# A change to a kernel

A Trainium2 kernel in Tile for eight cores. Each change is traced through the code before it is run; then its result is given, and at the end why.

## The inputs

From the reference program:

~~~python
kernel_name = 'mk_decoder_preln_d1_seqx_r8_921ffb'
~~~

The reference program's inputs, by name, type and shape, before any split over the cores:

~~~text
x: bfloat16 [16, 256, 128]
ctx_1024: bfloat16 [16, 1601, 128]
L0_attn_Wq: bfloat16 [128, 128]
L0_attn_bq: bfloat16 [128]
L0_attn_Wk: bfloat16 [128, 128]
L0_attn_bk: bfloat16 [128]
L0_attn_Wv: bfloat16 [128, 128]
L0_attn_bv: bfloat16 [128]
L0_attn_Wo: bfloat16 [128, 128]
L0_attn_bo: bfloat16 [128]
L0_xattn_prefix_k: bfloat16 [10, 128]
L0_xattn_prefix_v: bfloat16 [10, 128]
L0_ffn_wg: bfloat16 [64, 128]
L0_ffn_shared_w1: bfloat16 [768, 128]
L0_ffn_shared_w2: bfloat16 [128, 384]
L0_ffn_expert_w1: bfloat16 [64, 768, 128]
L0_ffn_expert_w2: bfloat16 [64, 128, 384]
~~~

## The kernel

This version passes the check below.

~~~python
from contextlib import ExitStack
import numpy as np
import ml_dtypes
from concourse import mybir
import concourse.bass as bass
from concourse.kernels.custom_comms.mesh import (
    tile_mesh_allgather_device,
    tile_mesh_alltoall_device,
)
BF = mybir.dt.bfloat16
F16 = mybir.dt.float16
F32 = mybir.dt.float32
I16 = mybir.dt.int16
I32 = mybir.dt.int32
ALU = mybir.AluOpType
ACT = mybir.ActivationFunctionType
AX = mybir.AxisListType
RG = [list(range(8))]
SHARD = ("core_a", "core_b", "hbm")
CAP = 160
def input_shard_spec():
    return {
        "x": (SHARD, None, None),
        "ctx_1024": (SHARD, None, None),
        "L0_ffn_expert_w1": (SHARD, None, None),
        "L0_ffn_expert_w2": (SHARD, None, None),
    }
def _consts():
    P = np.arange(128)
    ident = np.eye(128)
    upper = (P[:, None] <= P[None, :]).astype(np.float32)
    e, t = P // 32, P % 32
    same = e[:, None] == e[None, :]
    strict = (same & (t[:, None] < t[None, :])).astype(np.float32)
    incl = (same & (t[:, None] <= t[None, :])).astype(np.float32)
    causal = np.where(P[None, :] <= P[:, None], 0.0, -1e30)
    ones = np.ones((128, 128))
    tile128 = (t * 128.0 + 256.0)[:, None]
    cb = np.concatenate([ident, causal, ones, upper, strict, incl, tile128, tile128], 1)
    inv = 1.0 / 10000.0 ** (np.arange(0, 128, 2, dtype=np.float32) / 128)
    fr = np.repeat(np.arange(256, dtype=np.float32)[:, None] * inv[None], 2, -1)
    cos, sin = np.cos(fr).T, np.sin(fr).T
    sin = sin * np.where(P % 2 == 0, -1.0, 1.0)[:, None]
    ch = np.concatenate([cos, sin], 1)
    s = np.tile(P[:, None], (1, 5)).astype(np.float32)
    s[:, 4] = 128 + P % 32
    cf = np.concatenate([s, (e * 160.0)[:, None], (e[:, None] == np.arange(4)[None, :]) * 1.0], 1)
    return cb.astype(ml_dtypes.bfloat16), ch.astype(np.float16), cf.astype(np.float32)
def kernel(tc, ins, outs):
    E = mybir.EngineType
    with tc.manual_schedule(engines={E.DVE, E.PE, E.Activation}):
        _kernel(tc, ins, outs)
def _kernel(tc, ins, outs):
    E = mybir.EngineType
    nc = tc.nc
    out = outs[0]
    g = lambda n: ins["L0_" + n]
    x, ctx = ins["x"], ins["ctx_1024"]
    cb_np, ch_np, cf_np = _consts()
    cb_d = nc.inline_tensor(cb_np, name="cb_const")
    ch_d = nc.inline_tensor(ch_np, name="ch_const")
    cf_d = nc.inline_tensor(cf_np, name="cf_const")
    xall = nc.dram_tensor("xall", [4352, 192], F16)
    nc.scalar.preload_act_table_set("natural_log_exp_and_others")
    pid = nc.vector.partition_id()
    es = ExitStack()
    per = es.enter_context(tc.sbuf_pool(name="per", bufs=1))
    pre_cm = tc.sbuf_pool(name="pre", bufs=1)
    pre = pre_cm.__enter__()
    sp, aq, pq = nc.sync.dma_start, nc.scalar.dma_start, nc.gpsimd.dma_start
    V, S, T = nc.vector, nc.scalar, nc.tensor
    eps = per.tile([128, 1], F32, name="eps")
    scr = per.tile([128, 1], F32, name="scr")
    ident16 = per.tile([128, 128], F16, name="ident16")
    xb = per.tile([128, 2, 2, 128], BF, name="xb")
    ch = per.tile([128, 512], F16, name="ch")
    cb = per.tile([128, cb_np.shape[1]], BF, name="cb")
    cf = per.tile([128, cf_np.shape[1]], F32, name="cf")
    wq = per.tile([128, 4, 128], BF, name="wqkvo")
    wsw = per.tile([128, 2, 128], BF, name="wsw")
    bc = per.tile([128, 8], BF, name="bc")
    bcf = per.tile([128, 4], F32, name="bcf")
    bor = per.tile([1, 128], BF, name="bor")
    zrow = per.tile([1, 192], F16, name="zrow")
    va = [pre.tile([128, 13, 129], BF, name=f"va{b}") for b in range(2)]
    kl = [pre.tile([128, 128], BF, name=f"kl{b}") for b in range(2)]
    wgn = pre.tile([64, 128], BF, name="wgn")
    w1n = per.tile([128, 9, 2, 3, 128], BF, name="w1n")
    w2n = per.tile([128, 9, 384], BF, name="w2n")
    V.memset(eps[:], 1e-5)
    for b in range(2):
        V.memset(va[b][:, :, 128:129], 1.0)
    nc.gpsimd.memset(ident16[:], 0.0)
    nc.gpsimd.affine_select(
        out=ident16[:], in_=ident16[:], compare_op=ALU.not_equal, fill=1.0, base=0, pattern=[[-1, 128]], channel_multiplier=1)
    sp(out=xb[:, 0], in_=x[0, :, :].rearrange("(t p) c -> p t c", p=128))
    aq(out=wq[:, 0, :], in_=g("attn_Wq")[:, :])
    aq(out=wq[:, 1, :], in_=g("attn_Wk")[:, :])
    sp(out=xb[:, 1], in_=x[1, :, :].rearrange("(t p) c -> p t c", p=128))
    col = lambda n: g(n)[:].rearrange("(p o) -> p o", o=1)
    for i, n in enumerate(["attn_bq", "attn_bk"]):
        pq(out=bc[:, i : i + 1], in_=col(n))
        src = g(n)[:].rearrange("(p two) -> two p", two=2)
        dst = bc[:, 2 + i : 3 + i].rearrange("(p two) o -> two p o", two=2)
        for j in range(2):
            pq(out=dst[j], in_=src[1 - j].rearrange("(p o) -> p o", o=1))
    sp(out=ch[:], in_=ch_d[:, :])
    aq(out=wq[:, 2, :], in_=g("attn_Wv")[:, :])
    sp(out=cb[:], in_=cb_d[:, :])
    aq(out=wq[:, 3, :], in_=g("attn_Wo")[:, :])
    pq(out=bc[:, 4:5], in_=col("attn_bv"))
    pq(out=bor[:], in_=g("attn_bo")[:].rearrange("(o p) -> o p", o=1))
    for b in range(2):
        sp(out=va[b][0:65, 12, 0:128], in_=ctx[b, 1536:1601, :])
        sp(out=kl[b][0:65, :], in_=ctx[b, 1536:1601, :])
    for b in range(2):
        sp(out=va[b][:, 0:12, 0:128], in_=ctx[b, 0:1536, :].rearrange("(p j) c -> p j c", j=12))
        pq(out=kl[b][65:75, :], in_=g("xattn_prefix_k")[:, :])
        pq(out=va[b][65:75, 12, 0:128], in_=g("xattn_prefix_v")[:, :])
    sp(out=wgn[:], in_=g("ffn_wg")[:, :])
    sp(out=cf[:], in_=cf_d[:, :])
    sp(out=w1n[:, 8], in_=g("ffn_shared_w1")[:, :].rearrange("(a p f) h -> p a f h", a=2, p=128))
    sp(out=w2n[:, 8], in_=g("ffn_shared_w2")[:, :])
    for e in (0, 2, 4, 6, 1, 3, 5, 7):
        sp(out=w1n[:, e], in_=g("ffn_expert_w1")[e, :, :].rearrange("(a p f) h -> p a f h", a=2, p=128))
        if e == 0:
            sp(out=w2n[:, 0:8], in_=g("ffn_expert_w2")[:, :, :].rearrange("e h f -> h e f"))
    cosT, sinT = ch[:, 0:256], ch[:, 256:512]
    ident, causal, ones, upper, strict, incl = (cb[:, i * 128 : i * 128 + 128] for i in range(6))
    tile128 = cb[:, 768:770]
    s_k = lambda k: cf[:, k : k + 1]
    off160 = cf[:, 5:6]
    sel4 = cf[:, 6:10]
    M = per.tile([128, 2, 129], BF, name="M")
    iota_t = per.tile([128, 4096], I16, name="iota_t")
    iota_j = per.tile([128, 640], I16, name="iota_j")
    nc.gpsimd.memset(zrow[:], 0.0)
    pq(out=xall[128:129, :], in_=zrow[:])
    ps1_cm = tc.psum_pool(name="ps1", bufs=1)
    ps = ps1_cm.__enter__()
    NB = dict(S=3, B=2, C=1, T=2)
    def bk(tag, shape, dt=F32, name="bk"):
        return ps.tile(shape, dt, name=name, tag=tag, bufs=NB[tag])
    class Norm:
        def __init__(self, src, dst, name):
            n = len(src)
            self.src, self.dst, self.n = src, dst, n
            self.st = per.tile([128, n, 6], F32, name=name + "st")
            self.mv = per.tile([128, n, 2], F32, name=name + "mv")
            self.rs = per.tile([128, 2, n], F32, name=name + "rs")
        def stats(self, t):
            V.bn_stats(self.st[:, t, :], self.src[t])
            V.bn_aggr(self.mv[:, t, :], self.st[:, t, :])
        def rstd(self):
            S.activation(self.rs[:, 0, :], self.mv[:, :, 1], ACT.Ln, bias=eps[:])
            S.activation(self.rs[:, 1, :], self.rs[:, 0, :], ACT.Exp, scale=-0.5)
        def apply(self, t):
            V.tensor_scalar(
                out=self.dst[t], in0=self.src[t], scalar1=self.mv[:, t, 0:1], scalar2=self.rs[:, 1, t : t + 1],
                op0=ALU.subtract, op1=ALU.mult)
        def front(self):
            for t in range(self.n):
                V.bn_stats(self.st[:, t, :], self.src[t])
            for t in range(self.n):
                V.bn_aggr(self.mv[:, t, :], self.st[:, t, :])
            self.rstd()
        def back(self):
            for t in range(self.n):
                self.apply(t)
    kT = [pre.tile([128, 13 * 128], BF, name=f"kT{b}") for b in range(2)]
    wT = per.tile([128, 81 * 128], BF, name="wT")
    eidx = [8, 0, 2, 4, 6, 1, 3, 5, 7]
    w1T = lambda e, i: wT[:, (eidx.index(e) * 9 + i) * 128 : (eidx.index(e) * 9 + i + 1) * 128]
    w2T = lambda e, f: w1T(e, 6 + f)
    blocks = []
    for b in range(2):
        for j in range(13):
            if j < 12:
                blocks.append((kT[b], j * 128, va[b][:, j, 0:128], 128))
            else:
                blocks.append((kT[b], j * 128, kl[b][0:75, :], 75))
    for n, e in enumerate(eidx):
        for i in range(9):
            src = w1n[:, e, i // 3, i % 3, :] if i < 6 else w2n[:, e, :].rearrange("h (p f) -> h f p", f=3)[:, i - 6, :]
            blocks.append((wT, (n * 9 + i) * 128, src, 128))
    units = []
    for bl in blocks:
        if units and units[-1][0][0] is bl[0] and len(units[-1]) < 8:
            units[-1].append(bl)
        else:
            units.append([bl])
    pend = []
    def flush(eng):
        if pend:
            dst, o, w, tp = pend.pop()
            if eng is S:
                S.copy(dst[:, o : o + w], tp[:, 0:w])
            else:
                V.tensor_copy(dst[:, o : o + w], tp[:, 0:w])
    def fill(engs, alloc=None):
        for c in engs:
            flush(S if c == "S" else V)
            if units:
                u = units.pop(0)
                tp = alloc("XY"[len(units) % 2], [128, 1024], BF, "tp") if alloc else bk("T", [128, 1024], BF, "tp")
                w = 0
                for dst, o, src, kk in u:
                    T.transpose(tp[:, w : w + kk], src, ident[0:kk, 0:kk])
                    w += kk
                pend.append((u[0][0], u[0][1], w, tp))
    B2 = range(2)
    h1 = pre.tile([128, 4, 128], F16, name="h1")
    l1 = [Norm([xb[:, b, t, :] for t in B2], [h1[:, 2 * b + t, :] for t in B2], f"l1{b}") for b in B2]
    for b in B2:
        l1[b].front()
    d, s = (v.rearrange("p i (c two) -> p i c two", two=2) for v in (wsw[:], wq[:, 0:2, :]))
    S.copy(d[:, :, :, 0], s[:, :, :, 1])
    S.copy(d[:, :, :, 1], s[:, :, :, 0])
    for b in B2:
        l1[b].back()
    V.tensor_copy(bcf[:], bc[:, 0:4])
    hT = pre.tile([128, 512], F16, name="hT")
    for b in B2:
        hp = bk("CB"[b], [128, 256], F16, "hp")
        for t in B2:
            T.transpose(hp[:, t * 128 : (t + 1) * 128], h1[:, 2 * b + t, :], ident16[:])
        S.copy(hT[:, b * 256 : b * 256 + 256], hp[:])
    scale = 1.0 / float(np.sqrt(np.float32(128.0)))
    ra = [pre.tile([128, 2, 256], F16, name=f"ra{b}") for b in B2]
    rb = [pre.tile([128, 2, 256], F16, name=f"rb{b}") for b in B2]
    v = pre.tile([128, 4, 128], F16, name="v")
    pqu, pqs = {}, {}
    def rope_pe(b):
        o = slice(b * 256, b * 256 + 256)
        pqu[b], pqs[b] = bk("S", [128, 2, 256], F32, "pqu"), bk("SB"[b], [128, 2, 256], F32, "pqs")
        for dst, w in ((pqs[b], wsw), (pqu[b], wq)):
            for i in B2:
                T.matmul(dst[:, i, :], w[:, i, :], hT[:, o], start=True, stop=True)
        for i in B2:
            S.activation(ra[b][:, i, :], pqu[b][:, i, :], ACT.Identity, bias=bcf[:, i : i + 1])
    def rope_sin(b, i):
        V.scalar_tensor_tensor(
            out=rb[b][:, i, :], in0=pqs[b][:, i, :], scalar=bcf[:, 2 + i : 3 + i], in1=sinT, op0=ALU.add, op1=ALU.mult)
    def rope_cos(b):
        V.tensor_tensor(out=ra[b][:], in0=ra[b][:], in1=cosT.unsqueeze(1).to_broadcast([128, 2, 256]), op=ALU.mult)
    def rope_add(b):
        V.tensor_tensor(out=ra[b][:], in0=ra[b][:], in1=rb[b][:], op=ALU.add)
    def value():
        pv = bk("T", [128, 4, 128], F32, "pv")
        for t in range(4):
            T.matmul(pv[:, t, :], hT[:, t * 128 : (t + 1) * 128], wq[:, 2, :], start=True, stop=True)
        S.copy(v[:], pv[:])
    rope_pe(0)
    rope_pe(1)
    value()
    nc.gpsimd.tensor_copy(M[:, :, 128], tile128)
    nc.gpsimd.iota(iota_j[:, 0:512], pattern=[[160, 4], [1, 128]], base=0, channel_multiplier=0)
    nc.gpsimd.iota(iota_j[:, 512:640], pattern=[[160, 4], [1, 32]], base=128, channel_multiplier=0)
    for c in range(8):
        nc.gpsimd.iota(iota_t[:, c * 512 : c * 512 + 512], pattern=[[1, 512]], base=256 + c * 512, channel_multiplier=0)
    crow = pre.tile([128, 128], F32, name="crow")
    xc = pre.tile([128, 4, 128], F32, name="xc")
    def const_row():
        cps = bk("C", [128, 128], F32, "cps")
        T.matmul(cps[:], bc[:, 4:5].to_broadcast([128, 128]), wq[:, 3, :], start=True, stop=False)
        T.matmul(cps[:], ones[0:1, :], bor[:], start=False, stop=True)
        S.copy(crow[:], cps[:])
        for t in range(4):
            nc.gpsimd.tensor_tensor(out=xc[:, t, :], in0=xb[:, t // 2, t % 2, :], in1=crow[:], op=ALU.add)
    sums = per.tile([128, 2, 4], F32, name="sums")
    nm = per.tile([128, 2, 4], F32, name="nm")
    pr = [pre.tile([128, 384], F16, name=f"pr{b}") for b in B2]
    pT = [pre.tile([128, 384], F16, name=f"pT{b}") for b in B2]
    oT = [pre.tile([128, 256], F16, name=f"oT{b}") for b in B2]
    x1 = [per.tile([128, 2, 128], F32, name=f"x1_{b}") for b in B2]
    sc = {}
    hq = [pre.tile([128, 2, 128], F16, name=f"hq{b}") for b in B2]
    l2 = [Norm([x1[b][:, t, :] for t in B2], [hq[b][:, t, :] for t in B2], f"l2{b}") for b in B2]
    qT = [pre.tile([128, 256], F16, name=f"qT{b}") for b in B2]
    sls = (slice(0, 128), slice(128, 384))
    def scores(b):
        q, k = ra[b][:, 0, :], ra[b][:, 1, :]
        sc[b] = bk("B", [128, 384], F32, f"sc{b}")
        T.matmul(sc[b][:, 0:128], q[:, 0:128], k[:, 0:128], start=True, stop=False)
        T.matmul(sc[b][:, 0:128], ident, causal, start=False, stop=True)
        T.matmul(sc[b][:, 128:384], q[:, 128:256], k[:], start=True, stop=False)
        T.matmul(sc[b][:, 256:384], ident, causal, start=False, stop=True)
    def soft(b):
        for t, sl in enumerate(sls):
            V.tensor_reduce(out=nm[:, 0, 2 * b + t : 2 * b + t + 1], in_=sc[b][:, sl], axis=AX.X, op=ALU.max)
        V.tensor_scalar(
            out=nm[:, 1, 2 * b : 2 * b + 2], in0=nm[:, 0, 2 * b : 2 * b + 2], scalar1=-scale, scalar2=None, op0=ALU.mult)
        for t, sl in enumerate(sls):
            i = 2 * b + t
            S.activation(
                pr[b][:, sl], sc[b][:, sl], ACT.Exp, bias=nm[:, 1, i : i + 1], scale=scale, accum_out=sums[:, 0, i : i + 1])
    def ptrans(b):
        ptp = bk("S", [128, 384], F16, "ptp")
        for j in range(3):
            T.transpose(ptp[:, j * 128 : (j + 1) * 128], pr[b][:, j * 128 : (j + 1) * 128], ident16[:])
        V.tensor_copy(pT[b][:], ptp[:])
    def pvmul(b):
        op = bk("S", [128, 256], F32, "op")
        T.matmul(op[:], v[:, 2 * b, :], pT[b][:, 0:256], start=True, stop=False)
        T.matmul(op[:, 128:256], v[:, 2 * b + 1, :], pT[b][:, 256:384], start=False, stop=True)
        S.copy(oT[b][:], op[:])
        V.reciprocal(sums[:, 1, 2 * b : 2 * b + 2], sums[:, 0, 2 * b : 2 * b + 2])
    def oproj(b):
        pw = bk("S", [128, 2, 128], F32, "pw")
        for t in B2:
            T.matmul(pw[:, t, :], oT[b][:, t * 128 : (t + 1) * 128], wq[:, 3, :], start=True, stop=True)
        for t in B2:
            V.scalar_tensor_tensor(
                out=x1[b][:, t, :], in0=pw[:, t, :], scalar=sums[:, 1, 2 * b + t : 2 * b + t + 1], in1=xc[:, 2 * b + t, :],
                op0=ALU.mult, op1=ALU.add)
        l2[b].front()
    def query(b):
        l2[b].back()
        hp = bk("CB"[b], [128, 256], F16, "hp2")
        for t in B2:
            T.transpose(hp[:, t * 128 : (t + 1) * 128], hq[b][:, t, :], ident16[:])
        S.copy(qT[b][:], hp[:])
    rope_sin(0, 0)
    rope_sin(0, 1)
    rope_cos(0)
    rope_add(0)
    scores(0)
    fill("S")
    rope_sin(1, 0)
    rope_sin(1, 1)
    soft(0)
    rope_cos(1)
    rope_add(1)
    fill("S")
    scores(1)
    const_row()
    ptrans(0)
    soft(1)
    pvmul(0)
    ptrans(1)
    fill("S")
    oproj(0)
    pvmul(1)
    fill("S")
    query(0)
    oproj(1)
    fill("S")
    x2 = [per.tile([128, 2, 128], F32, name=f"x2_{b}") for b in B2]
    x2h = [per.tile([128, 2, 128], F16, name=f"x2h_{b}") for b in B2]
    dg = pre.tile([128, 4, 128], BF, name="dg")
    mx = per.tile([128, 4, 5], F32, name="mx")
    rd = per.tile([128, 4], F32, name="rd")
    xp = [pre.tile([128, 13, 128], F16, name=f"xp{u}") for u in range(4)]
    qu = lambda u: qT[u // 2][:, (u % 2) * 128 : (u % 2 + 1) * 128]
    po = {}
    sqt = {}
    def sq_pe(u, c):
        n = min(512, 1611 - c * 512)
        sqt[u, c] = bk("S", [128, 512], F32, "sq")
        T.matmul(sqt[u, c][:, 0:n], qu(u), kT[u // 2][:, c * 512 : c * 512 + n], start=True, stop=True)
    def sq_max(u, c):
        V.reduce_max(mx[:, u, c : c + 1], sqt[u, c][:, 0 : min(512, 1611 - c * 512)], axis=AX.X)
    def sq_end(u):
        V.tensor_reduce(out=mx[:, u, 4:5], in_=mx[:, u, 0:4], axis=AX.X, op=ALU.max, negate=True)
        V.tensor_scalar(out=dg[:, u, :], in0=ident, scalar1=mx[:, u, 4:5], scalar2=None, op0=ALU.mult)
    def sq(u, c):
        sq_pe(u, c)
        sq_max(u, c)
        if c == 3:
            sq_end(u)
    def sT(u, gi):
        j0 = gi * 4
        n = min(4, 13 - j0)
        kk = 128 if gi < 3 else 75
        s_ = bk("B", [128, 4, 128], F32, "sT")
        for j in range(j0, j0 + n):
            T.matmul(s_[0:kk, j - j0, :], kT[u // 2][:, j * 128 : j * 128 + kk], qu(u), start=True, stop=False)
            T.matmul(s_[0:kk, j - j0, :], ones[:, 0:kk], dg[:, u, :], start=False, stop=True)
        S.activation(xp[u][0:kk, j0 : j0 + n, :], s_[0:kk, 0:n, :], ACT.Exp)
    def pvx(u, gi):
        if gi == 0:
            po[u] = bk("C", [128, 129], F32, "po")
        j0 = gi * 4
        for j in range(j0, min(j0 + 4, 13)):
            kk = 128 if j < 12 else 75
            T.matmul(po[u][:], xp[u][0:kk, j, :], va[u // 2][0:kk, j, :], start=(j == 0), stop=(j == 12))
    def x2u(u):
        b, t = u // 2, u % 2
        V.reciprocal(rd[:, u : u + 1], po[u][:, 128:129])
        V.scalar_tensor_tensor(
            out=x2[b][:, t, :], in0=po[u][:, 0:128], scalar=rd[:, u : u + 1], in1=x1[b][:, t, :], op0=ALU.mult, op1=ALU.add)
    xs = per.tile([128, 4, 192], F16, name="xs")
    hT3 = per.tile([128, 512], F16, name="hT3")
    mk = per.tile([128, 4, 64], BF, name="mk")
    wgT = per.tile([128, 64], BF, name="wgT")
    x2T = per.tile([128, 512], F16, name="x2T")
    m8 = per.tile([128, 4, 8], F32, name="m8")
    nmx = per.tile([128, 4], F32, name="nmx")
    rep = per.tile([128, 4, 64], F32, name="rep")
    ex = per.tile([128, 4, 64], F32, name="ex")
    e8 = per.tile([128, 4, 8], F32, name="e8")
    den = per.tile([128, 2, 4], F32, name="den")
    l3 = [Norm([x2[b][:, t, :] for t in B2], [xs[:, 2 * b + t, 0:128] for t in B2], f"l3{b}") for b in B2]
    lp = {}
    def gate_pe(b):
        hp = bk("S", [128, 256], F16, "hp3")
        for t in B2:
            T.transpose(hp[:, t * 128 : (t + 1) * 128], xs[:, 2 * b + t, 0:128], ident16[:])
        S.copy(hT3[:, b * 256 : b * 256 + 256], hp[:])
    def gate_lp(b):
        lp[b] = bk("S", [128, 2, 64], F32, "lp")
        for t in B2:
            o = b * 256 + t * 128
            T.matmul(lp[b][:, t, :], hT3[:, o : o + 128], wgT[:], start=True, stop=True)
    def top8(b):
        r = slice(2 * b, 2 * b + 2)
        for t in B2:
            V.max(m8[:, 2 * b + t, :], lp[b][:, t, :])
        for t in B2:
            V.match_replace(rep[:, 2 * b + t, :], m8[:, 2 * b + t, :], lp[b][:, t, :], -3.0e38)
        V.tensor_tensor(out=mk[:, r, :], in0=rep[:, r, :], in1=lp[b][:], op=ALU.is_lt)
        V.tensor_scalar(out=nmx[:, r], in0=m8[:, r, 0], scalar1=-1.0, scalar2=None, op0=ALU.mult)
    def gexp(b):
        for t in B2:
            i = 2 * b + t
            S.activation(e8[:, i, :], m8[:, i, :], ACT.Exp, bias=nmx[:, i : i + 1], accum_out=den[:, 0, i : i + 1])
            S.activation(ex[:, i, :], lp[b][:, t, :], ACT.Exp, bias=nmx[:, i : i + 1])
    def gw(b):
        r = slice(2 * b, 2 * b + 2)
        V.tensor_scalar(out=den[:, 0, r], in0=den[:, 0, r], scalar1=1.1920929e-07, scalar2=None, op0=ALU.max)
        V.reciprocal(den[:, 1, r], den[:, 0, r])
        V.tensor_tensor(out=ex[:, r, :], in0=ex[:, r, :], in1=mk[:, r, :], op=ALU.mult)
        V.tensor_tensor(
            out=xs[:, r, 128:192], in0=ex[:, r, :], in1=den[:, 1, r].unsqueeze(2).to_broadcast([128, 2, 64]), op=ALU.mult)
    xv = xall[256:4352, :].rearrange("(r b t p) c -> b r t p c", r=8, b=2, t=2)
    def publish(b):
        tile_mesh_allgather_device(
            tc, xv[b], xs[:, 2 * b : 2 * b + 2, :], "R p t c -> S R t p c", replica_groups=RG, stream=f"h{b}")
    for c in range(4):
        sq_pe(0, c)
        sq_max(0, c)
        if c == 1:
            query(1)
    sq_end(0)
    for c in range(4):
        sq(1, c)
    fill("S")
    for gi in range(4):
        sT(0, gi)
        sq(2, gi)
    fill("S")
    for gi in range(4):
        sT(1, gi)
        if gi < 2:
            pvx(0, 2 * gi)
            pvx(0, 2 * gi + 1)
        if gi == 1:
            x2u(0)
        sq(3, gi)
    fill("S")
    tpg = bk("T", [128, 64], BF, "tpg")
    T.transpose(tpg[:], wgn[:], ident[0:64, 0:64])
    for gi in range(4):
        sT(2, gi)
        if gi < 2:
            pvx(1, 2 * gi)
            pvx(1, 2 * gi + 1)
        if gi == 1:
            x2u(1)
            l3[0].stats(0)
            l3[0].stats(1)
    l3[0].rstd()
    sT(3, 0)
    S.copy(wgT[:], tpg[:])
    l3[0].back()
    sT(3, 1)
    for gi in range(2):
        pvx(2, gi)
    gate_pe(0)
    sT(3, 2)
    for gi in range(2, 4):
        pvx(2, gi)
    sT(3, 3)
    gate_lp(0)
    x2u(2)
    l3[1].stats(0)
    top8(0)
    for gi in range(4):
        pvx(3, gi)
    gexp(0)
    fill("S")
    x2u(3)
    l3[1].stats(1)
    l3[1].rstd()
    gw(0)
    publish(0)
    l3[1].back()
    fill("S")
    gate_pe(1)
    gate_lp(1)
    fill("S")
    top8(1)
    snd = per.tile([128, 2, 128], BF, name="snd")
    cp = bk("S", [128, 2, 128], F32, "cp")
    for gg in B2:
        lm = mk[:].rearrange("p t (e g) -> p (t e) g", g=2)[:, :, gg]
        T.matmul(cp[:, gg, :], lm, upper, start=True, stop=True)
    V.tensor_copy(snd[:], cp[:])
    with tc.collective(replica_groups=RG, shared_outs=[M[:]], sems=1, stream="m") as cc:
        (recv,) = cc.sems
        inc = 0
        for gg in B2:
            inc += cc.remote_dma_broadcast_einops(
                M[:, gg, 0:128], snd[:, gg, :], remote_sem=recv, rearrange="R (t S e) f -> S (e R t) f", sizes=dict(t=4, e=4))
        cc.wait_inc(recv, inc, acquire=[M[:]])
    gexp(1)
    gw(1)
    publish(1)
    nc.scalar.activation(scr[:], eps[:], ACT.Silu)
    for b in B2:
        nc.gpsimd.tensor_copy(x2h[b][:], x2[b][:])
    fill("S")
    flush(S)
    ps1_cm.__exit__(None, None, None)
    pre_cm.__exit__(None, None, None)
    ps2 = es.enter_context(tc.psum_pool(name="ps2", bufs=1, reuse_waits="tile"))
    moe = es.enter_context(tc.sbuf_pool(name="moe", bufs=1, reuse_waits="tile"))
    NB2 = dict(Q=4, U=2, X=1, Y=1)
    def b2(tag, shape, dt=F32, name="b2"):
        return ps2.tile(shape, dt, name=name, tag=tag, bufs=NB2[tag])
    gs = moe.tile([128, 3, 512], BF, name="gs")
    rng = moe.tile([128, 2, 2], F32, name="rng")
    H = [moe.tile([128, 2, 640], BF, name=f"H{gg}") for gg in B2]
    idf = moe.tile([128, 10], F32, name="idf")
    idi = moe.tile([128, 10], I32, name="idi")
    wsl = moe.tile([128, 10], F32, name="wsl")
    ST = moe.tile([128, 12, 2, 1024], BF, name="ST")
    xg = moe.tile([128, 10, 192], F16, name="xg")
    XT = [moe.tile([128, 4, 160], F16, name=f"XT{gg}") for gg in B2]
    GT = [moe.tile([128, 3, 4, 160], BF, name=f"GT{gg}") for gg in B2]
    Yw = moe.tile([128, 10, 128], BF, name="Yw")
    sa = moe.tile([128, 3, 512], BF, name="sa")
    sl3 = moe.tile([128, 3, 512], BF, name="sl3")
    def shared_up(f):
        a, c = b2("U", [128, 512], name="pa"), b2("U", [128, 512], name="pc")
        T.matmul(c[:], w1T(8, 3 + f), hT3[:], start=True, stop=True)
        T.matmul(a[:], w1T(8, f), hT3[:], start=True, stop=True)
        S.activation(sl3[:, f, :], c[:], ACT.Silu)
        S.copy(sa[:, f, :], a[:])
    bp = b2("Y", [128, 2, 2], name="bp")
    T.matmul(bp[:, 0, :], strict, M[:, :, 127], start=True, stop=True)
    T.matmul(bp[:, 1, :], incl, M[:, :, 127], start=True, stop=True)
    V.tensor_scalar(out=rng[:], in0=bp[:], scalar1=float(CAP), scalar2=off160, op0=ALU.min, op1=ALU.add)
    G = {}
    def masks(gg):
        V.tensor_scalar(out=H[gg][:, 0, :], in0=iota_j[:], scalar1=rng[:, 0, gg : gg + 1], scalar2=None, op0=ALU.is_ge)
        V.tensor_scalar(
            out=H[gg][:, 1, :], in0=iota_j[:], scalar1=rng[:, 1, gg : gg + 1], scalar2=-1.0, op0=ALU.is_ge, op1=ALU.mult)
        V.tensor_scalar(
            out=M[:, gg, 0:128], in0=M[:, gg, 0:128], scalar1=bp[:, 0, gg : gg + 1], scalar2=255.0, op0=ALU.add, op1=ALU.min)
    def gmul(n):
        gg, k = done[n]
        G[n] = b2("Q", [128, 129], name="G")
        for h in B2:
            T.matmul(G[n][:], H[gg][:, h, k * 128 : (k + 1) * 128], M[:, gg, :], start=(h == 0), stop=(h == 1))
    def slots(n):
        gg, k = done[n]
        kk = gg * 5 + k
        jk = moe.tile([128, 128], BF, name="jk", bufs=2)
        V.tensor_scalar(
            out=jk[:], in0=G[n][:, 0:128], scalar1=s_k(k), scalar2=G[n][:, 128:129], op0=ALU.is_le, op1=ALU.add,
            accum_out=idf[:, kk : kk + 1])
        V.tensor_copy(idi[:, kk : kk + 1], idf[:, kk : kk + 1])
        nc.gpsimd.indirect_dma_start(
            xg[:, kk, :], None, xall[:, :], bass.IndirectOffsetOnAxis(ap=idi[:, kk : kk + 1], axis=0))
    stv = iota_t[:].rearrange("p (h c i f) -> p h i c f", h=2, c=4, i=2)
    stx = lambda kk, hi: kk if not hi else 10 + kk // 5
    def onehot(kk, i, hi=0, at=None, eng=V):
        eng.tensor_scalar(
            out=ST[:, stx(kk, hi) if at is None else at, i, :].rearrange("p (c f) -> p c f", c=4), in0=stv[:, hi, i],
            scalar1=idf[:, kk : kk + 1], scalar2=None, op0=ALU.is_equal)
    def weight(n):
        gg, k = done[n]
        kk = gg * 5 + k
        if k < 4:
            V.tensor_copy(wsl[:, kk : kk + 1], xg[:, kk, bass.ds(pid * 8 + (128 + 2 * k + gg), 1)])
        else:
            jw = moe.tile([128, 4], F32, name="jw", bufs=2)
            wv = moe.tile([128, 8], F32, name="wv", bufs=2)
            V.tensor_copy(wv[:], xg[:, kk, bass.ds(pid * 8 + 128, 8)])
            V.scalar_tensor_tensor(
                out=jw[:], in0=wv[:].rearrange("p (k g) -> p k g", g=2)[:, :, gg], scalar=1.0, in1=sel4, op0=ALU.mult, op1=ALU.mult,
                accum_out=wsl[:, kk : kk + 1])
    def xpose(n):
        gg, k = done[n]
        kk = gg * 5 + k
        xq = b2("X", [128, 128], F16, "xq")
        T.transpose(xq[:], xg[:, kk, 0:128], ident16[:])
        if k < 4:
            S.copy(XT[gg][:, k, 0:128], xq[:])
        else:
            S.copy(XT[gg][:, :, 128:160], xq[:].rearrange("p (e s) -> p e s", e=4))
    def up(n):
        gg, k = done[n]
        e = k * 2 + gg
        c, a = b2("U", [128, 3, 160], name="ec"), b2("U", [128, 3, 160], name="ea")
        for f in range(3):
            T.matmul(c[:, f, :], w1T(e, 3 + f), XT[gg][:, k, :], start=True, stop=True)
        for f in range(3):
            T.matmul(a[:, f, :], w1T(e, f), XT[gg][:, k, :], start=True, stop=True)
        sl = moe.tile([128, 3, 160], BF, name="sle", bufs=2)
        S.activation(sl[:], c[:], ACT.Silu)
        weight(n)
        V.tensor_tensor(out=GT[gg][:, :, k, :], in0=a[:], in1=sl[:], op=ALU.mult)
    def down(n):
        gg, k = done[n]
        kk = gg * 5 + k
        y = b2("Y", [128, 128], name="y")
        if k < 4:
            for f in range(3):
                T.matmul(y[:], GT[gg][:, f, k, 0:128], w2T(k * 2 + gg, f), start=(f == 0), stop=(f == 2))
        else:
            for kq in range(4):
                for f in range(3):
                    T.matmul(
                        y[32 * kq : 32 * kq + 32, :], GT[gg][:, f, kq, 128:160], w2T(kq * 2 + gg, f),
                        start=(f == 0), stop=(f == 2), tile_position=(0, 32 * kq))
        S.activation(Yw[:, kk, :], y[:], ACT.Copy, scale=wsl[:, kk : kk + 1])
    done = [(0, 4), (0, 0), (0, 1), (0, 2), (0, 3), (1, 4), (1, 0), (1, 1), (1, 2), (1, 3)]
    KK = [gg * 5 + k for gg, k in done]
    accs = {}
    def comb(i, hi, n, start, stop, tag="Q", at=None):
        for h in B2:
            qi = (i, hi, h)
            if start:
                accs[qi] = b2(tag[h % len(tag)], [128, 512], name="acc")
            T.matmul(
                accs[qi][:], Yw[:, KK[n], :], ST[:, stx(KK[n], hi) if at is None else at, i, h * 512 : h * 512 + 512],
                start=start, stop=stop)
    so = [moe.tile([128, 8, 256], BF, name=f"so{i}") for i in B2]
    def evac(i, hi, h, eng):
        dst = so[i][:, 4 * hi + 2 * h : 4 * hi + 2 * h + 2, :].rearrange("p c f -> p (c f)")
        if eng is S:
            S.copy(dst, accs[i, hi, h][:])
        else:
            V.tensor_copy(dst, accs[i, hi, h][:])
    pool_order = tc.manual_schedule(engines={E.Pool})
    pool_order.__enter__()
    shared_up(0)
    masks(0)
    for n in range(4):
        gmul(n)
    slots(0)
    gmul(4)
    slots(1)
    shared_up(1)
    fill("S", b2)
    slots(2)
    masks(1)
    gmul(5)
    gmul(6)
    slots(3)
    gmul(7)
    slots(4)
    gmul(8)
    slots(5)
    gmul(9)
    shared_up(2)
    fill("S", b2)
    slots(6)
    slots(7)
    slots(8)
    slots(9)
    for f in range(3):
        nc.gpsimd.tensor_tensor(out=gs[:, f, :], in0=sa[:, f, :], in1=sl3[:, f, :], op=ALU.mult)
    while units or pend:
        fill("S", b2)
    for b in B2:
        xt = b2("XY"[b], [128, 256], F16, "xt")
        for t in B2:
            T.transpose(xt[:, t * 128 : (t + 1) * 128], x2h[b][:, t, :], ident16[:])
        S.copy(x2T[:, b * 256 : b * 256 + 256], xt[:])
    fl = moe.tile([128, 2, 4], BF, name="fl")
    fi = moe.tile([1, 9], I32, name="fi")
    V.tensor_scalar(
        out=fl[:], in0=idf[:].rearrange("p (g k) -> p g k", k=5)[:, :, 0:4], scalar1=2303.5, scalar2=None, op0=ALU.is_gt)
    def flags():
        fp_ = b2("Y", [1, 8], name="flp")
        T.matmul(fp_[:], ones[:, 0:1], fl[:].rearrange("p g k -> p (g k)"), start=True, stop=True)
        V.tensor_copy(fi[:, 0:8], fp_[:])
        with nc.allow_low_precision("counts up to 1024"):
            V.tensor_reduce(out=fi[:, 8:9], in_=fp_[:], axis=AX.X, op=ALU.add)
    def flag_load():
        return nc.values_load(
            fi[0:1, 8:9], engines=[E.PE, E.DVE], min_val=0, max_val=1024, skip_runtime_bounds_check_because="a count")
    order = [1, 2, 3, 4, 0, 6, 7, 8, 9, 5]
    ready, low = [], [[], []]
    def step_down(n):
        down(n)
        ready.append(n)
    def step_comb(i, n):
        comb(i, 0, n, not low[i], len(low[i]) == 9)
        low[i].append(n)
    def hot(n):
        for i in B2:
            onehot(KK[n], i)
    xpose(0)
    xpose(1)
    hot(1)
    up(1)
    xpose(2)
    for n in (0, 5):
        for i in B2:
            onehot(KK[n], i, 1, eng=nc.gpsimd)
    pool_order.__exit__(None, None, None)
    up(2)
    hot(2)
    xpose(3)
    step_down(1)
    for n in (3, 4, 6, 7, 8, 9):
        up(n)
        hot(n)
        if n == 4:
            xpose(5)
            flags()
        if n < 9:
            xpose(6 if n == 4 else n + 1)
        old = list(ready)
        ready.clear()
        for m in old:
            step_comb(0, m)
            step_comb(1, m)
        if n == 6:
            step_down(4)
            weight(0)
            hot(0)
            step_down(0)
        else:
            step_down(n - 1)
    weight(5)
    hot(5)
    for m in ready:
        step_comb(0, m)
        step_comb(1, m)
    flag = flag_load()
    step_down(9)
    step_down(5)
    for i in B2:
        comb(i, 1, 0, True, False, ("UU", "XY")[i])
    for i in B2:
        step_comb(i, 9)
        step_comb(i, 5)
        for h in B2:
            evac(i, 0, h, (S, V)[h])
        comb(i, 1, 5, False, True)
    def rare(i):
        with tc.If(flag > 0):
            for n in range(1, 10):
                if n != 5:
                    onehot(KK[n], i, 1, KK[n])
                    comb(i, 1, n, False, True, at=KK[n])
    def finish(i):
        rare(i)
        evac(i, 1, 0, S)
        evac(i, 1, 1, V)
        ri = moe.tile([128, 8, 256], BF, name=f"ri{i}")
        tile_mesh_alltoall_device(tc, ri[:], so[i][:], replica_groups=RG, stream=f"a{i}")
        return ri
    def total(i, ri):
        fo = moe.tile([128, 2, 128], BF, name=f"fo{i}")
        fp = [b2("U", [128, 128], name="fp") for t in B2]
        for t in B2:
            tok = bass.ds(i * 256 + t, 128, step=2)
            for f in range(3):
                T.matmul(fp[t][:], gs[:, f, tok], w2T(8, f), start=(f == 0), stop=False)
            T.matmul(fp[t][:], x2T[:, tok], ident16[:], start=False, stop=False)
        for t in B2:
            for r in range(8):
                T.matmul(fp[t][:], ri[:, r, bass.ds(t, 128, step=2)], ident, start=False, stop=(r == 7))
        S.copy(fo[:, 0, :], fp[0][:])
        V.tensor_copy(fo[:, 1, :], fp[1][:])
        og = moe.tile([128, 8, 256], BF, name=f"og{i}")
        tile_mesh_allgather_device(
            tc, og[:], fo[:].rearrange("p t c -> p (t c)"), "R p f -> S p R f", replica_groups=RG, stream=f"o{i}")
        nc.sync.dma_start(out=out[:, :, :].rearrange("(r b) (p t) c -> b p r (t c)", b=2, t=2)[i], in_=og[:])
    ri0 = finish(0)
    ri1 = finish(1)
    total(0, ri0)
    total(1, ri1)
    es.close()
~~~

## The check

Each version is built for the chip and then run in the instruction-level simulator with its race detector on. The run must end, and the outputs must be finite and agree with the reference within bounds. A version can fail by a data race, a semaphore race, a deadlock, NaN or inf, wrong values, a read of memory that it has not written, or a refusal by the build. The simulator fills memory that was never written with NaN and refuses most reads of bytes that still belong to an earlier tile. Tile gives a tile its slot at its first write; tiles of one tag take their slots in the order in which the code first writes them, while other ready work may be reordered; a deadlock over slots is found when the kernel is built.

## Change 1, to the kernel above

~~~diff
--- before.py
+++ after.py
@@ -542,7 +542,8 @@
     sa = moe.tile([128, 3, 512], BF, name="sa")
     sl3 = moe.tile([128, 3, 512], BF, name="sl3")
     def shared_up(f):
-        a, c = b2("U", [128, 512], name="pa"), b2("U", [128, 512], name="pc")
+        tag = "Q" if f else "U"
+        a, c = b2(tag, [128, 512], name="pa"), b2(tag, [128, 512], name="pc")
         T.matmul(c[:], w1T(8, 3 + f), hT3[:], start=True, stop=True)
         T.matmul(a[:], w1T(8, f), hT3[:], start=True, stop=True)
         S.activation(sl3[:, f, :], c[:], ACT.Silu)
@@ -653,7 +654,6 @@
     slots(0)
     gmul(4)
     slots(1)
-    shared_up(1)
     fill("S", b2)
     slots(2)
     masks(1)
@@ -665,21 +665,10 @@
     gmul(8)
     slots(5)
     gmul(9)
-    shared_up(2)
-    fill("S", b2)
     slots(6)
     slots(7)
     slots(8)
     slots(9)
-    for f in range(3):
-        nc.gpsimd.tensor_tensor(out=gs[:, f, :], in0=sa[:, f, :], in1=sl3[:, f, :], op=ALU.mult)
-    while units or pend:
-        fill("S", b2)
-    for b in B2:
-        xt = b2("XY"[b], [128, 256], F16, "xt")
-        for t in B2:
-            T.transpose(xt[:, t * 128 : (t + 1) * 128], x2h[b][:, t, :], ident16[:])
-        S.copy(x2T[:, b * 256 : b * 256 + 256], xt[:])
     fl = moe.tile([128, 2, 4], BF, name="fl")
     fi = moe.tile([1, 9], I32, name="fi")
     V.tensor_scalar(
@@ -709,14 +698,18 @@
     hot(1)
     up(1)
     xpose(2)
+    shared_up(1)
+    up(2)
+    hot(2)
+    xpose(3)
+    step_down(1)
+    shared_up(2)
+    for f in range(3):
+        nc.gpsimd.tensor_tensor(out=gs[:, f, :], in0=sa[:, f, :], in1=sl3[:, f, :], op=ALU.mult)
     for n in (0, 5):
         for i in B2:
             onehot(KK[n], i, 1, eng=nc.gpsimd)
     pool_order.__exit__(None, None, None)
-    up(2)
-    hot(2)
-    xpose(3)
-    step_down(1)
     for n in (3, 4, 6, 7, 8, 9):
         up(n)
         hot(n)
@@ -725,6 +718,14 @@
             flags()
         if n < 9:
             xpose(6 if n == 4 else n + 1)
+        if n == 3:
+            while units or pend:
+                fill("S", lambda t_, *r: b2("X", *r))
+        if n == 7:
+            xt = b2("X", [128, 512], F16, "xt")
+            for t in range(4):
+                T.transpose(xt[:, t * 128 : (t + 1) * 128], x2h[t // 2][:, t % 2, :], ident16[:])
+            S.copy(x2T[:], xt[:])
         old = list(ready)
         ready.clear()
         for m in old:
@@ -742,17 +743,10 @@
     for m in ready:
         step_comb(0, m)
         step_comb(1, m)
+    step_down(9)
+    comb(0, 1, 0, True, False, "U")
+    step_down(5)
     flag = flag_load()
-    step_down(9)
-    step_down(5)
-    for i in B2:
-        comb(i, 1, 0, True, False, ("UU", "XY")[i])
-    for i in B2:
-        step_comb(i, 9)
-        step_comb(i, 5)
-        for h in B2:
-            evac(i, 0, h, (S, V)[h])
-        comb(i, 1, 5, False, True)
     def rare(i):
         with tc.If(flag > 0):
             for n in range(1, 10):
@@ -783,8 +777,17 @@
         tile_mesh_allgather_device(
             tc, og[:], fo[:].rearrange("p t c -> p (t c)"), "R p f -> S p R f", replica_groups=RG, stream=f"o{i}")
         nc.sync.dma_start(out=out[:, :, :].rearrange("(r b) (p t) c -> b p r (t c)", b=2, t=2)[i], in_=og[:])
-    ri0 = finish(0)
-    ri1 = finish(1)
+    def last(i):
+        step_comb(i, 9)
+        step_comb(i, 5)
+        evac(i, 0, 0, S)
+        evac(i, 0, 1, V)
+        if i:
+            comb(i, 1, 0, True, False, "XY")
+        comb(i, 1, 5, False, True)
+        return finish(i)
+    ri0 = last(0)
+    ri1 = last(1)
     total(0, ri0)
     total(1, ri1)
     es.close()
~~~

### Trace

1. The hunks, in the diff's order.
 - `shared_up`: tag `U` for f=0, tag `Q` for f=1 and 2 (tiles `pa`, `pc`, one 2 KiB bank each).
 - `shared_up(1)` is removed from before the first `fill("S", b2)`. That fill itself stays, between `slots(1)` and `slots(2)`.
 - Removed after `gmul(9)`: `shared_up(2)`, the second `fill("S", b2)`, the `gs` products, the `while units or pend` drain, and the two `xt` tiles in X and Y.
 - `shared_up(1)`, `up(2)`, `hot(2)`, `xpose(3)`, `step_down(1)`, `shared_up(2)` and `gs` now stand before the Pool `onehot` calls.
 - Inside the loop: at n=3 the drain with every tile in tag X; at n=7 one `xt` of [128,512] F16 in X.
 - Tail: `step_down(9)`, then `comb(0, 1, 0, True, False, "U")`, then `step_down(5)`, then `flag_load`. A new `last(i)` does the closing combs, the evacuations, the XY accumulators for i=1, and `finish(i)`.

2. Slots and order. `NB2 = dict(Q=4, U=2, X=1, Y=1)` gives eight banks, so X and Y hold one tile each. PE, Activation and DVE are under `manual_schedule`, so each executes its stream as written. A tile's slot goes back after its last accessor, and the next tile of the tag takes it at its first write.

3. Q traffic. The order is G0 to G9, then pc and pa of f=1, pc and pa of f=2, then four `acc`. G6 to G9 occupy the four slots at the end of the gmul run, and `slots(6)` to `slots(9)` read them on DVE well before `shared_up(1)`. Both tiles of f=1 end in `S.activation` and `S.copy` within the call; the same goes for f=2. The first `acc` tiles arrive at n=3, because `ready` is [1] then. All four slots are free by that point, which settles Q.

4. How much does the retained `fill("S", b2)` do? The unit count has to be formed. `blocks` holds 13 for kT[0], 13 for kT[1] and 81 for wT. Units are cut at 8 or at a change of destination: 8+5, 8+5, then ten of 8 and one of 1. That is 4 + 11 = 15 units.

5. Fills before `ps1_cm.__exit__`: after `scores(0)` (1), after `rope_add(1)` (2), after `ptrans(1)` (3), after `pvmul(1)` (4), after `oproj(1)` (5), after the `sq(1, c)` loop (6), after the `sT(0, gi)` loop (7), after the `sT(1, gi)` loop (8), after `gexp(0)` (9), after `l3[1].back()` (10), after `gate_lp(1)` (11), after the `x2h` copies (12). Twelve units are popped, and `flush(S)` empties `pend`. Three units remain: blocks 64-71, 72-79 and 80 of wT.

6. The retained fill, run by hand. `flush(S)` finds `pend` empty. `u = units.pop(0)` leaves `len(units)` = 2, so `"XY"[2 % 2]` is X, and `tp` is a [128,1024] BF tile of 2048 bytes, the one X bank. Eight `T.transpose` instructions write it, and `pend.append(...)` leaves its evacuation unissued. The only reader of this `tp` is the `S.copy` of the next `flush`.

7. Where is that next `flush`? In the old order it came with the second `fill("S", b2)` after `shared_up(2)`, and the `while` drained the rest before any `xpose`. Both are deleted. The remaining caller is `while units or pend: fill("S", lambda t_, *r: b2("X", *r))` under `if n == 3`, inside the main loop. No other `fill` or `flush` is printed in between.

8. What writes X in between? `xpose(0)` does `xq = b2("X", [128, 128], F16, "xq")`, then `T.transpose(xq[:], xg[:, kk, 0:128], ident16[:])`, then for k=4 an `S.copy` into `XT[0]`. Then come `xpose(1)`, `xpose(2)` and `xpose(3)`, and `xpose(4)` in the n=3 trip ahead of the drain (the `if n < 9` line precedes `if n == 3`). So five `xq` tiles want the slot before `tp` is read.

9. Can the cycle be escaped by reordering? The `xq` transpose on PE needs the slot that `tp` holds, and so needs the `S.copy` of `tp`. On Activation that copy stands after the `S.copy` reading the first `xq`, which needs the PE transpose. Activation is under `manual_schedule`, and nothing ends it before the end of `kernel`; `pool_order` covers only Pool. So PE waits on Activation's later copy, and Activation waits on PE. There is one X slot, so no second buffer relieves it.

10. Does the answer hang on the parity of the count? Had the tile landed in Y, `step_down(1)` writes `y = b2("Y", ...)` before the n=3 drain, with Activation's `Yw` copy in front of the flush in the same way. Only an empty `units` would avoid it, and step 5 leaves three.

11. Remaining places, briefly. Weights: blocks 64 to 80 are most of expert 5 and all of expert 7, first used by `up(8)` and `up(9)`, later than n=3. The n=7 `xt` takes 1024 bytes, and the `xq` of `xpose(8)` before it is copied by S at once; `x2T` is read only in `total`.

12. Tail. `comb(0, 1, 0, ..., "U")` reads the `Yw` column written by `step_down(0)` in the n=6 trip, and `up(9)` has released both U tiles to S and V readers by then. For i=1, X and Y are free after `step_down(5)`. `fp` takes U after `finish(0)` evacuates. `gs` on Pool reads `sa` and `sl3` after all three `shared_up` calls, and the Pool one-hots that follow need only `idf`. These places show no second fault.

13. Weighing: the unflushed `tp` in the single X bank is met at `xpose(0)`, on every schedule, since both streams involved are fixed. The slot allocator would find no way to place `xq`, so the forecast is a deadlock over slots, reported when the kernel is built.

Verdict before the run: it deadlocks (chance of passing: 3 in 100).

### Result

The version deadlocked.

~~~text
concourse.bass_interp.DeadlockException: Deadlock detected!
Tile xq_1000 (needed by I-1001, InstMatmult from kernel.py::599) is waiting for a slot of tag 'X' of pool 'ps2' (bufs=1); all of that tag's slots are held by tp_922.
If the tiles on a line above must be live at the same time, raise bufs= for their tag or give some of them another tag.
Core 0, ins I-1002, InstTensorCopy from kernel.py::603 deadlocked waiting for instruction I-1001, InstMatmult from kernel.py::599 to complete in instruction I-1002
Core 0, ins I-1004, InstMatmult from kernel.py::599 deadlocked waiting for instruction I-1001, InstMatmult from kernel.py::599 to start in instruction I-1004
Core 0, ins I-1005, InstTensorCopy from kernel.py::601 deadlocked waiting for instruction I-1004, InstMatmult from kernel.py::599 to complete in instruction I-1005
Core 0, ins I-1005, InstTensorCopy from kernel.py::601 deadlocked waiting for instruction I-1001, InstMatmult from kernel.py::599 to start in instruction I-1005
Core 0, ins I-1005, InstTensorCopy from kernel.py::601 deadlocked waiting for instruction I-1002, InstTensorCopy from kernel.py::603 to start in instruction I-1005
Core 0, ins I-1010, InstMatmult from kernel.py::609 deadlocked waiting for instruction I-1002, InstTensorCopy from kernel.py::603 to complete in instruction I-1010
Core 0, ins I-1010, InstMatmult from kernel.py::609 deadlocked waiting for instruction I-1005, InstTensorCopy from kernel.py::601 to complete in instruction I-1010
Core 0, ins I-1010, InstMatmult from kernel.py::609 deadlocked waiting for instruction I-1004, InstMatmult from kernel.py::599 to start in instruction I-1010
Core 0, ins I-1011, InstMatmult from kernel.py::609 deadlocked waiting for instruction I-1002, InstTensorCopy from kernel.py::603 to complete in instruction I-1011
Core 0, ins I-1011, InstMatmult from kernel.py::609 deadlocked waiting for instruction I-
~~~

## Trying a fix

Steps 6 to 9 found this fault. The slot line's tp_922 is the unflushed tile of the retained fill("S", b2); xq_1000, needed by I-1001, is the first xpose's. A repair must put no unflushed tp in X: the n=3 drain already handles all three units.

~~~diff
--- before.py
+++ after.py
@@ -655,5 +655,4 @@
     gmul(4)
     slots(1)
-    fill("S", b2)
     slots(2)
     masks(1)
~~~

The n=3 drain now takes three units instead of two, each tile flushed before the next takes X, and the last flush empties pend. Blocks 64 to 80 serve experts 5 and 7, first used by up(8) and up(9), so their weights are in time. The risk is a fault hidden in the reordered tail: the U and XY accumulators around rare(0). The counts of the Q accumulators close: eight low combs, then 9 and 5. A pass is likely. Chance of passing: 88 in 100.

The patched version passed the check.

The patched version passed the check; it was not run on a chip. The patch cures the fault: the n=3 drain evacuates each `tp` before the next takes X. It gives up the early transposes of one unit between the `slots` calls. "A repair must put no unflushed tp in X" is too strong: a `fill("S")` that pops a unit leaves its tile pending, and flushing it before `xpose(0)` would also break the cycle. The moved hunks passed together; none was tested alone.

## Why change 1 failed

The rule comes from the code and the message: with one slot and fixed engine order, the last reader of a tile must not stand behind the copy of a later tile of the same tag. In the passing kernel the second `fill` and the `while units or pend` drain emptied `pend` before any `xq`, so Activation issued each `tp` copy ahead of the first `xq` copy.

On a chip. The build stops while the instructions are being ordered, so no program exists and nothing reaches a chip.

The trace in hindsight. The forecast was right. Steps 6 to 9 decided it, and the recounts hold: 15 units, twelve popped, three left, then two after the pop, so X.

Step 10 holds for the version as written, where no flush stands between the kept fill and the n=3 drain: there, "Only an empty `units` would avoid it". It is not a rule about repairs: the patched version still has three units at that point, but leaves them all to the drain, so `pend` is empty when the first `xq` tiles use X.

Steps 3, 11 and 12 found no second fault, and the patched version passed with those lines unchanged. Step 12 says that the Pool one-hots "need only `idf`"; they also read `iota_t` through `stv`. Pool itself filled `iota_t` much earlier, so the forecast does not turn on it. No step rested on left-out lines.

To carry over. When a drain of deferred evacuations is moved later, check whether a tile is still pending in a one-slot tag, and whether its copy now stands behind the next tile of that tag on an engine with fixed order.
